# Start-up reordering: first K round early, state scan interleaved with the remaining K rounds

A Trainium2 kernel in raw Bass, reviewed for correctness before it was run.

## The reference

~~~python
import numpy as np
import jax
import jax.numpy as jnp
def _softmax(x, axis=-1):
    return jax.nn.softmax(x, axis=axis)
def _gelu(x):
    return jax.nn.gelu(x, approximate=True)
def _silu(x):
    return jax.nn.silu(x)
def _sigmoid(x):
    return jax.nn.sigmoid(x)
def _layernorm(x, axis=-1, eps=1e-05):
    m = jnp.mean(x, axis=axis, keepdims=True)
    v = jnp.var(x, axis=axis, keepdims=True)
    return (x - m) / jnp.sqrt(v + eps)
def _scatter_add(tgt, idx, src, axis=0):
    return tgt.at[idx].add(src)
def _segment_sum(src, seg, n):
    return jax.ops.segment_sum(src, seg, n)
kernel_name = 'mk_adaln_ffn_d1_seqx_r2_647b9e'
def setup_inputs(seed: int=0):
    np.random.seed(seed)
    _w = jnp.asarray
    def _rec_inputs():
        import jax
        import jax.numpy as jnp
        _rk = jax.random.key(seed)
        x = -0.0003929 + 0.9999 * jax.random.normal(jax.random.fold_in(_rk, 1), (32, 128, 2048), jnp.float32)
        _lenS = 128 - jax.random.randint(jax.random.fold_in(_rk, 7), (32,), 0, max(1, 128 // 4) + 1, jnp.int32)
        _lenS2 = 128 - jax.random.randint(jax.random.fold_in(_rk, 8), (32,), 0, max(1, 128 // 4) + 1, jnp.int32)
        itok_B_78_3631 = jax.random.randint(jax.random.fold_in(_rk, 11), (32,), 78, 1816, jnp.int32)
        return (x, itok_B_78_3631)
    x, itok_B_78_3631 = _rec_inputs()
    def _L0_cond_setup():
        import math
        import jax, jax.numpy as jnp
        import numpy as np
        B, H, N, L = (16, 128, 64, 2048)
        DT_MIN, DT_MAX = (0.001, 0.1)
        def _get_kernel(log_dt, C, log_A_real, A_imag, length):
            dt = jnp.exp(log_dt)
            Cc = C[..., 0] + 1j * C[..., 1]
            A = -jnp.exp(log_A_real) + 1j * A_imag
            dtA = A * dt[:, None]
            Ct = Cc * (jnp.exp(dtA) - 1.0) / A
            P = dtA[:, :, None] * jnp.arange(length, dtype=jnp.float32)
            K = 2.0 * jnp.einsum('hn,hnl->hl', Ct, jnp.exp(P)).real
            return K
        key = jax.random.key(seed)
        ks = jax.random.split(key, 5)
        u = jax.random.normal(ks[0], (B, H, L), dtype=jnp.float32)
        log_dt = jax.random.uniform(ks[1], (H,), dtype=jnp.float32) * (math.log(DT_MAX) - math.log(DT_MIN)) + math.log(DT_MIN)
        C = jax.random.normal(ks[2], (H, N, 2), dtype=jnp.float32)
        log_A_real = jnp.log(0.5 * jnp.ones((H, N), dtype=jnp.float32))
        A_imag = math.pi * jnp.broadcast_to(jnp.arange(N, dtype=jnp.float32), (H, N))
        D = jax.random.normal(ks[3], (H,), dtype=jnp.float32)
        length = jax.random.randint(ks[4], (B,), 1, L + 1, dtype=jnp.int32)
        return {'u': u, 'log_dt': log_dt, 'C': C, 'log_A_real': log_A_real, 'A_imag': A_imag, 'D': D, 'length': length}
    _L0_cond_all = _L0_cond_setup()
    _L0_cond_in = {k: v for k, v in _L0_cond_all.items() if k in ('log_dt', 'C', 'log_A_real', 'A_imag', 'D')}
    del _L0_cond_all
    def _L0_ffn_setup():
        import jax, jax.numpy as jnp
        import numpy as np
        H = 2048
        I = 1024
        SWIGLU_LIMIT = 10.0
        QMAX = 127.0
        def _quantize_weight(w):
            s = jnp.maximum(jnp.max(jnp.abs(w), axis=1) / QMAX, 1e-08)
            q = jnp.clip(jnp.round(w / s[:, None]), -QMAX, QMAX)
            return (q.astype(jnp.float32), s.astype(jnp.float32))
        def _dynamic_quant(x, inv_smooth):
            xs = x.astype(jnp.float32) * inv_smooth
            scale = jnp.maximum(jnp.max(jnp.abs(xs), axis=-1, keepdims=True) / QMAX, 1e-08)
            q = jnp.clip(jnp.round(xs / scale), -QMAX, QMAX)
            return (q, scale)
        def _quant_gemm(q, x_scale, w_q, w_scale):
            acc = q @ w_q.T
            return acc * x_scale * w_scale[None, :]
        key = jax.random.key(seed)
        ks = jax.random.split(key, 4)
        x = jax.random.normal(ks[0], (2, 2048, H), dtype=jnp.float32)
        w_gate, s_wgate = _quantize_weight(jax.random.normal(ks[1], (I, H)) * 0.02)
        w_up, s_wup = _quantize_weight(jax.random.normal(ks[2], (I, H)) * 0.02)
        w_down, s_wdown = _quantize_weight(jax.random.normal(ks[3], (H, I)) * 0.02)
        inv_gate = jnp.ones((H,), jnp.float32)
        inv_up = jnp.ones((H,), jnp.float32)
        inv_inter = jnp.ones((I,), jnp.float32)
        return {'x': x, 'w_gate': w_gate, 's_wgate': s_wgate, 'w_up': w_up, 's_wup': s_wup, 'w_down': w_down, 's_wdown': s_wdown, 'inv_gate': inv_gate, 'inv_up': inv_up, 'inv_inter': inv_inter}
    _L0_ffn_all = _L0_ffn_setup()
    _L0_ffn_in = {k: v for k, v in _L0_ffn_all.items() if k in ('w_gate', 's_wgate', 'w_up', 's_wup', 'w_down', 's_wdown', 'inv_gate', 'inv_up', 'inv_inter')}
    del _L0_ffn_all
    return {'x': x, 'itok_B_78_3631': itok_B_78_3631, 'L0_cond_log_dt': _L0_cond_in['log_dt'], 'L0_cond_C': _L0_cond_in['C'], 'L0_cond_log_A_real': _L0_cond_in['log_A_real'], 'L0_cond_A_imag': _L0_cond_in['A_imag'], 'L0_cond_D': _L0_cond_in['D'], 'L0_ffn_w_gate': _L0_ffn_in['w_gate'], 'L0_ffn_s_wgate': _L0_ffn_in['s_wgate'], 'L0_ffn_w_up': _L0_ffn_in['w_up'], 'L0_ffn_s_wup': _L0_ffn_in['s_wup'], 'L0_ffn_w_down': _L0_ffn_in['w_down'], 'L0_ffn_s_wdown': _L0_ffn_in['s_wdown'], 'L0_ffn_inv_gate': _L0_ffn_in['inv_gate'], 'L0_ffn_inv_up': _L0_ffn_in['inv_up'], 'L0_ffn_inv_inter': _L0_ffn_in['inv_inter']}
def reference(x, itok_B_78_3631, L0_cond_log_dt, L0_cond_C, L0_cond_log_A_real, L0_cond_A_imag, L0_cond_D, L0_ffn_w_gate, L0_ffn_s_wgate, L0_ffn_w_up, L0_ffn_s_wup, L0_ffn_w_down, L0_ffn_s_wdown, L0_ffn_inv_gate, L0_ffn_inv_up, L0_ffn_inv_inter):
    import jax
    import jax.numpy as jnp
    def _L0_cond_ref(u, log_dt, C, log_A_real, A_imag, D, length):
        import math
        import jax, jax.numpy as jnp
        import numpy as np
        B, H, N, L = (16, 128, 64, 2048)
        DT_MIN, DT_MAX = (0.001, 0.1)
        def _get_kernel(log_dt, C, log_A_real, A_imag, length):
            dt = jnp.exp(log_dt)
            Cc = C[..., 0] + 1j * C[..., 1]
            A = -jnp.exp(log_A_real) + 1j * A_imag
            dtA = A * dt[:, None]
            Ct = Cc * (jnp.exp(dtA) - 1.0) / A
            P = dtA[:, :, None] * jnp.arange(length, dtype=jnp.float32)
            K = 2.0 * jnp.einsum('hn,hnl->hl', Ct, jnp.exp(P)).real
            return K
        Bq, Hq, Lq = u.shape
        K = _get_kernel(log_dt, C, log_A_real, A_imag, Lq)
        n = 2 * Lq
        kf = jnp.fft.rfft(K, n=n)
        uf = jnp.fft.rfft(u, n=n)
        y = jnp.fft.irfft(uf * kf[None], n=n)[..., :Lq]
        y = y + u * D[:, None]
        mask = (jnp.arange(Lq)[None, :] < length[:, None]).astype(u.dtype)
        return y * mask[:, None, :]
    def _L0_ffn_ref(x, w_gate, s_wgate, w_up, s_wup, w_down, s_wdown, inv_gate, inv_up, inv_inter):
        import jax, jax.numpy as jnp
        import numpy as np
        H = 2048
        I = 1024
        SWIGLU_LIMIT = 10.0
        QMAX = 127.0
        def _quantize_weight(w):
            s = jnp.maximum(jnp.max(jnp.abs(w), axis=1) / QMAX, 1e-08)
            q = jnp.clip(jnp.round(w / s[:, None]), -QMAX, QMAX)
            return (q.astype(jnp.float32), s.astype(jnp.float32))
        def _dynamic_quant(x, inv_smooth):
            xs = x.astype(jnp.float32) * inv_smooth
            scale = jnp.maximum(jnp.max(jnp.abs(xs), axis=-1, keepdims=True) / QMAX, 1e-08)
            q = jnp.clip(jnp.round(xs / scale), -QMAX, QMAX)
            return (q, scale)
        def _quant_gemm(q, x_scale, w_q, w_scale):
            acc = q @ w_q.T
            return acc * x_scale * w_scale[None, :]
        orig_shape = x.shape
        x_flat = x.reshape(-1, H).astype(jnp.bfloat16)
        qg, sg = _dynamic_quant(x_flat, inv_gate)
        qu, su = _dynamic_quant(x_flat, inv_up)
        gate_out = _quant_gemm(qg, sg, w_gate, s_wgate)
        up_out = _quant_gemm(qu, su, w_up, s_wup)
        inter = jax.nn.silu(gate_out) * up_out
        inter = jnp.clip(inter, -SWIGLU_LIMIT, SWIGLU_LIMIT).astype(jnp.bfloat16)
        qi, si = _dynamic_quant(inter, inv_inter)
        out = _quant_gemm(qi, si, w_down, s_wdown)
        return out.reshape(orig_shape)
    x = x + _L0_ffn_ref(_L0_cond_ref(x, L0_cond_log_dt, L0_cond_C, L0_cond_log_A_real, L0_cond_A_imag, L0_cond_D, itok_B_78_3631), L0_ffn_w_gate, L0_ffn_s_wgate, L0_ffn_w_up, L0_ffn_s_wup, L0_ffn_w_down, L0_ffn_s_wdown, L0_ffn_inv_gate, L0_ffn_inv_up, L0_ffn_inv_inter)
    return x
_drawn_inputs = setup_inputs
def setup_inputs(seed=0):
    import zlib
    import numpy as np
    out = dict(_drawn_inputs(seed))
    spreads = {'L0_cond_log_A_real': (-0.6931471824645996, 0.2),
     'L0_ffn_inv_gate': (1.0, 0.2),
     'L0_ffn_inv_up': (1.0, 0.2),
     'L0_ffn_inv_inter': (1.0, 0.2)}
    factors = {}
    for name, (base, spread) in spreads.items():
        noise = np.random.default_rng([zlib.crc32(name.encode()), seed]).standard_normal(out[name].shape)
        drawn = base * np.exp(spread * noise) if base else spread * noise
        out[name] = jnp.asarray(drawn.astype(out[name].dtype))
    for name, factor in factors.items():
        out[name] = (out[name] * factor).astype(out[name].dtype)
    return out
~~~

## The kernel before

This version passed the check below.

Parts that the change does not touch are left out, as marked.

~~~python
import math
import concourse.bass as bass
from concourse import mybir
from contextlib import ExitStack
F32 = mybir.dt.float32
BF16 = mybir.dt.bfloat16
F16 = mybir.dt.float16
I32 = mybir.dt.int32
U8 = mybir.dt.uint8
ALU = mybir.AluOpType
ACT = mybir.ActivationFunctionType
AX = mybir.AxisListType
B, H, L = 32, 128, 2048
INNER = 1024
P = 128
NB = L // P
CPG = P // B
GROUPS = H // CPG
COLS = NB * B
MODES = 64
SUPER = 2 * P
STATES = L // SUPER - 1
SCOLS = STATES * B
STEPS = 3
SPLITS = ((0, 6), (1, 5), (2, 4), (4, 7))
KIN = INNER // P
QMAX = 127.0
ROUND = 1.5 * 2.0 ** 23
KSCALE = 128.0
LIMIT = 10.0
IN_STEPS = 9
PAD = P
KROW = PAD + SUPER
NPOW = 11
LOG_C, NC_E = 5, 32
NC_F = SUPER // NC_E
ROUND_H = 512 // NC_E
K_ROUNDS = H // ROUND_H
GROW_H = 96
FIRST_H = 2 * CPG
W_P1, W_P2, W_LAM, W_E1, W_E2, W_ALL = 0, 5, 10, 16, 24, 32
TWO_PI = 2.0 * math.pi
C1 = 6.28125
C2 = 0.0019350051879882812
C3 = TWO_PI - C1 - C2
LN2_HI = 0.693359375
LN2_LO = math.log(2.0) - LN2_HI
def program(nc, x_tok, x_conv, lens, log_dt, c_ri, log_ar, a_im, d_row, w_gate, s_gate, w_up, s_up,
            w_down, s_down, inv_gate, inv_up, inv_inter, out):
    ctx = ExitStack()
    with ctx:
        def sb(name, shape, dt):
            return ctx.enter_context(nc.sbuf_tensor(name, shape, dt))
        def ps(name, shape, dt):
            return ctx.enter_context(nc.psum_tensor(name, shape, dt))
        def sem(name):
            return ctx.enter_context(nc.semaphore(name))
        kpad = nc.dram_tensor("kpad", (H, 2, KROW), F16, kind="Internal")
        z_dram = nc.dram_tensor("z_dram", (P, H * NC_E), F32, kind="Internal")
        e_dram = nc.dram_tensor("e_dram", (P, H * 2 * NC_F), F32, kind="Internal")
        lam_dram = nc.dram_tensor("lam_dram", (P, GROUPS, 2 * 2 * STEPS * CPG), F16, kind="Internal")
# ... lines 62 to 103 left out
        hup = xs[:, 0, INNER:L]
        hb = xs[:, 0, INNER:INNER + INNER // 2].bitcast(BF16)
        qi = xs[:, 0, INNER + INNER // 2:L].bitcast(BF16)
        xsi = hgate
        qiT = tab_t[:, 0:2, :, :].rearrange("p a b c -> p (a b c)").bitcast(BF16).rearrange("p (k t) -> p k t", t=P)
        halfpi = sb("halfpi", [P, 1], F32)
        room = wd[:, :, :].rearrange("p a b -> p (a b)").bitcast(F32)
        z_all = room.rearrange("p (f h c) -> p f h c", f=2, h=H)
        grow_t = xs[:, :, :].rearrange("p f (h c) -> p f h c", h=H)
        grow_s = inv_gu[:, 1, :].rearrange("p (f h c) -> p f h c", f=2, h=H)
        win = xs[:, :, :].rearrange("p f l -> p (f l)").rearrange("p (w k n) -> p w k n", k=2, n=MODES)
        win_f = xo[:, 0:L // 2].rearrange("p (w k n) -> p w k n", k=2, n=MODES)
        z32 = xo[:, L // 2:L].rearrange("p (a r n) -> p a r n", r=2, n=MODES)
        e_all = inv_gu[:, 0, :].rearrange("p (h e a) -> p h e a", e=2, a=NC_F)
        zb = sw_d[:, 0:2 * (NPOW + 1) * MODES].rearrange("p (k r n) -> p k r n", r=2, n=MODES)
        nz = NPOW * MODES
        qf = q[:, :, :].rearrange("p a b -> p (a b)").bitcast(F32)
        qTf = qT[:, :, :, :].rearrange("p a b c -> p (a b c)").bitcast(F32)
        pw_x, pw_t = qf[:, 0:nz], qf[:, nz:2 * nz]
        pw_n, pw_f = qTf[:, 0:nz], qTf[:, nz:2 * nz]
        pw_a, pw_w, pw_m, pw_q = (room[:, k * nz:(k + 1) * nz] for k in range(4))
        zt_p = qf[:, 0:10 * H].rearrange("p (w h) -> p w h", h=H)
        zt_f = qTf[:, 0:NC_F * H].rearrange("p (w h) -> p w h", h=H)
# ... lines 127 to 179 left out
        wf_ready = sem("wf_ready")
        we_raw = sem("we_raw")
        we_ready = sem("we_ready")
        turned = sem("turned")
        moved_p = sem("moved_p")
        moved_e = sem("moved_e")
        moved_f = sem("moved_f")
        lam16_ready = sem("lam16_ready")
        lam_out = sem("lam_out")
        z_ready = sem("z_ready")
        z_one = sem("z_one")
        z_out = sem("z_out")
        z_rest = sem("z_rest")
        e_out = sem("e_out")
        k_done = sem("k_done")
        k_fixed = sem("k_fixed")
        k_hi = sem("k_hi")
        k_lo = sem("k_lo")
        k_out = [sem(f"k_out{s}") for s in range(2)]
        mask_ready = sem("mask_ready")
# ... lines 200 to 249 left out
        def parts(i):
            if not is_int(i):
                return True, True, True, True
            return i < GROUPS, i + 1 < GROUPS, 1 <= i <= GROUPS, i >= 2
        def iterations(engine, one):
            for i in range(3):
                one(i)
            with engine.Fori(3, GROUPS - 1) as i:
                one(i)
            for i in range(GROUPS - 1, GROUPS + 2):
                one(i)
        def grow(engine, then, ready, hs):
            m = hs.stop - hs.start
            for k in range(LOG_C):
                n = 2 ** k
                lo, hi = slice(0, n), slice(n, 2 * n)
                room = grow_s if k < LOG_C - 1 else grow_t
                p1 = zt_p[:, k, hs].unsqueeze(2).to_broadcast([P, m, n])
                p2 = zt_p[:, LOG_C + k, hs].unsqueeze(2).to_broadcast([P, m, n])
                if k == LOG_C - 1:
                    engine.wait_ge(turned, 10)
                for f in range(2):
                    engine.tensor_tensor(out=z_all[:, f, hs, hi], in0=z_all[:, f, hs, lo], in1=p1, op=ALU.mult)
                    last = engine.tensor_tensor(out=room[:, f, hs, lo], in0=z_all[:, 1 - f, hs, lo], in1=p2,
                                                op=ALU.mult)
                then(last)
                engine.tensor_tensor(out=z_all[:, 0, hs, hi], in0=z_all[:, 0, hs, hi], in1=room[:, 0, hs, lo],
                                     op=ALU.add)
                last = engine.tensor_tensor(out=z_all[:, 1, hs, hi], in0=z_all[:, 1, hs, hi], in1=room[:, 1, hs, lo],
                                            op=ALU.subtract)
                if k < LOG_C - 1:
                    then(last)
            last.then_inc(ready, 1)
        def entry(k):
            at = W_LAM + k
            return turn_ps[at // 4][:, P * (at % 4):P * (at % 4) + P].rearrange("p (g c) -> p g c", c=CPG)
        @block.sync
        def _(sp):
            sp.dma_start(ea[:, 0:1], log_dt.rearrange("(h o) -> h o", o=1)).then_inc(par_in, 16)
            sp.dma_start(ea[:, 1:1 + MODES], log_ar).then_inc(par_in, 16)
            sp.dma_start(ai, a_im).then_inc(par_in, 16)
            sp.dma_start(cin, c_ri).then_inc(par_in, 16)
            sp.dma_start(drow, d_row.rearrange("(o h) -> o h", o=1)).then_inc(drow_in, 16)
            sp.dma_start(len_t, lens.partition_broadcast(P)).then_inc(len_in, 16)
            sp.wait_ge(zero_set, 1)
            sp.dma_start(kp[:, :, 0:PAD], zero).then_inc(zero_out, 16)
            sp.wait_ge(lam16_ready, 2)
            sp.dma_start(ld, lam16).then_inc(lam_out, 16)
            sp.wait_ge(we_ready, 1)
            sp.wait_ge(wf_ready, 1)
            for row, src in ((inv_i, inv_inter), (sw_g, s_gate), (sw_u, s_up), (sw_d, s_down)):
                sp.dma_start(row[:, :], src.partition_broadcast(P)).then_inc(tab_in, 16)
            sp.wait_ge(moved_e, 4)
            sp.dma_start(ed, e_all.rearrange("p h e a -> p (h e a)")).then_inc(e_out, 16)
            sp.wait_ge(z_ready, 2)
            za = z_all[:, 0, :, :].rearrange("p h c -> p (h c)")
            sp.dma_start(zd[:, 0:FIRST_H * NC_E], za[:, 0:FIRST_H * NC_E]).then_inc(z_out, 16)
            sp.wait_ge(mask_ready, 1)
            def load_x(g, c):
                if not (is_int(g) and g == 0 and c == 0):
                    if c == 0:
                        sp.wait_ge(u_lo, CPG * g - 1)
                    elif c == 2:
                        sp.wait_ge(u_lo, CPG * g + 1)
                    elif not (is_int(g) and g < 2):
                        sp.wait_ge(qT_done, 4 * g - 6)
                    elif g == 1:
# ... lines 317 to 322 left out
            def load_z(g):
                for rows, f, p0 in ((slice(0, P), 0, 0), (slice(0, 64), 1, 64), (slice(64, P), 1, 0)):
                    sp.dma_start(zs[rows, f, :, :].rearrange("p h c -> p (h c)"),
                                 bass.AP(z_dram, g * (CPG * NC_E) + p0 * H * NC_E,
                                         [[H * NC_E, rows.stop - rows.start], [1, CPG * NC_E]])).then_inc(zs_in, 16)
                sp.dma_start(es[:, :, :, :].rearrange("p h e a -> p (h e a)"),
                             bass.AP(e_dram, g * (CPG * 2 * NC_F), [[2 * H * NC_F, P], [1, CPG * 2 * NC_F]])
# ... lines 330 to 332 left out
            def one(i):
# ... lines 334 to 338 left out
                if state:
                    load_x(i + 1, 0)
                    load_x(i + 1, 1)
                    load_x(i + 1, 3)
                    load_x(i + 1, 2)
                    if down:
                        sp.wait_ge(dn_done, 4 * (i - 2) + 4)
                    else:
                        sp.wait_ge(conv_done, CPG * i + 4)
                    load_t(i + 1)
                    if not (is_int(i) and i + 2 >= GROUPS):
                        sp.wait_ge(d_step, 2 * (i + 2))
                        load_z(i + 2)
                        sp.wait_ge(lam_ready, 2 * STEPS * (i + 2))
                        load_lam(i + 2)
                if is_int(i) and i == GROUPS + 1:
                    for n in range(4):
                        sp.wait_ge(o_ready, 4 * (i - 2) + n + 1)
                        part = slice(512 * n, 512 * n + 512)
                        sp.dma_start(out[i - 2, :, part], xo[:, part]).then_inc(o_out, 16)
                elif down:
                    sp.wait_ge(o_ready, 4 * (i - 2) + 4)
                    sp.dma_start(out[i - 2, :, :], xo[:, :]).then_inc(o_out, 16)
            for c in (0, 1, 3):
                load_x(0, c)
            sp.wait_ge(lam_out, 16)
            load_lam(0)
            sp.wait_ge(z_out, 16)
            sp.wait_ge(e_out, 16)
            sp.wait_ge(zs_in, 64)
            for row, src in ((inv_gu[:, 0, :], inv_gate), (inv_gu[:, 1, :], inv_up)):
                sp.dma_start(row, src.partition_broadcast(P)).then_inc(tab_in, 16)
            for t in range(0, K_ROUNDS, 2):
                sp.wait_ge(k_hi, t + 2)
                sp.wait_ge(k_lo, t + 2)
                rows = slice(ROUND_H * t, ROUND_H * t + 2 * ROUND_H)
                for g in range(2):
                    sp.dma_start(kp[rows, g, PAD:KROW].rearrange("h (a c) -> a h c", c=NC_E),
                                 k_st[0:NC_F, g, rows, :]).then_inc(k_out[min(t, 1)], 16)
            load_x(0, 2)
            sp.wait_ge(k_out[0], 32)
            sp.wait_ge(zero_out, 16)
            load_t(0)
            sp.dma_start(zd[:, FIRST_H * NC_E:H * NC_E], za[:, FIRST_H * NC_E:H * NC_E]).then_inc(z_rest, 16)
            sp.wait_ge(d_step, 2)
            load_z(1)
            sp.wait_ge(lam_ready, 2 * STEPS)
            load_lam(1)
            sp.wait_ge(z_rest, 16)
            sp.wait_ge(k_out[1], 32 * (K_ROUNDS // 2 - 1))
            for i in range(3):
                one(i)
# ... lines 391 to 396 left out
        def _(pool):
# ... lines 398 to 428 left out
            parts_done = [0]
            def turn_c(ins):
                parts_done[0] += 1
                ins.then_inc(cplx, 1)
                pool.wait_ge(cplx, parts_done[0])
            def product(dst_r, dst_i, a_r, a_i, b_r, b_i, m):
# ... lines 435 to 437 left out
                pool.tensor_tensor(out=t2, in0=a_r, in1=b_i, op=ALU.mult)
                turn_c(pool.tensor_tensor(out=t3, in0=a_i, in1=b_r, op=ALU.mult))
                pool.tensor_tensor(out=dst_r, in0=t0, in1=t1, op=ALU.subtract)
                turn_c(pool.tensor_tensor(out=dst_i, in0=t2, in1=t3, op=ALU.add))
            pool.wait_ge(zb_ready, 1)
            for a, k in ((1, 5), (2, 6), (4, 7)):
                last = pool.tensor_scalar(z32[:, a, :, :], zb[:, k, :, :], 1.0, 1.0, ALU.mult, ALU.mult)
            turn_c(last)
            for a, m, k in ((3, 1, 2), (5, 3, 4)):
                src = z32[:, 1:1 + m, :, :]
                mul = z32[:, k, :, :].unsqueeze(1).to_broadcast([P, m, 2, MODES])
                product(z32[:, a:a + m, 0, :], z32[:, a:a + m, 1, :], src[:, :, 0, :], src[:, :, 1, :],
                        mul[:, :, 0, :], mul[:, :, 1, :], m)
            for ready, v, dst_r, dst_i, raw in (
                    (g_ready, zb[:, NPOW, :, :], win_f[:, :, 0, :], win_f[:, :, 1, :], wf_raw),
                    (r_ready, root, win[:, W_E1:W_E2, 0, :], win[:, W_E2:W_ALL, 1, :], we_raw)):
                pool.wait_ge(ready, 1)
                mul = v.unsqueeze(1).to_broadcast([P, NC_F - 1, 2, MODES])
                product(dst_r[:, 1:NC_F, :], dst_i[:, 1:NC_F, :], z32[:, 1:NC_F, 0, :], z32[:, 1:NC_F, 1, :],
                        mul[:, :, 0, :], mul[:, :, 1, :], NC_F - 1)
                pool.tensor_scalar(dst_r[:, 0, :], v[:, 0, :], 1.0, 1.0, ALU.mult, ALU.mult)
                pool.tensor_scalar(dst_i[:, 0, :], v[:, 1, :], 1.0, 1.0, ALU.mult, ALU.mult).then_inc(raw, 1)
            pool.wait_ge(z_one, 1)
            grow(pool, turn_c, z_ready, slice(GROW_H, H))
            def make_d(g, first):
                pool.wait_ge(zs_in, 64 * g + 64)
                if not first:
                    pool.wait_ge(s_done, CPG * g)
                for f, dst in ((0, d32), (1, d32b)):
                    if f and not first:
                        pool.wait_ge(step_done, STEPS * g)
                    pool.tensor_tensor(out=dst, in0=zs[:, f, :, :].unsqueeze(2).to_broadcast([P, CPG, NC_F, NC_E]),
                                       in1=es[:, :, f, :].unsqueeze(3).to_broadcast([P, CPG, NC_F, NC_E]),
                                       op=ALU.mult).then_inc(d_step, 1)
                pool.wait_ge(d_step, 2 * g + 2)
                pool.tensor_tensor(out=d32, in0=d32, in1=d32b, op=ALU.add).then_inc(d_ready, 1)
            def low_part(g, c):
                pool.wait_ge(u_hi, CPG * g + c + 1)
                pool.tensor_tensor(out=u[:, c, 1, :], in0=x_at[c], in1=u[:, c, 0, :], op=ALU.subtract).then_inc(u_lo, 1)
            def rotation(g, j, v):
                if j == 0 and v == 0:
                    pool.wait_ge(ls_in, 16 * g + 16)
                    pool.wait_ge(d_ready, g + 1)
# ... lines 481 to 521 left out
            pool.wait_ge(z_rest, 16)
            pool.wait_ge(k_done, K_ROUNDS)
            group(1)
            with pool.Fori(2, GROUPS) as g:
                group(g)
        @block.scalar
        def _(act):
# ... lines 529 to 544 left out
            for t in range(3):
                act.wait_ge(turned, t + 1)
                n = min(4, W_LAM - 4 * t)
                act.activation(zt_p[:, 4 * t:4 * t + n, :], turn_ps[t][:, 0:P * n].rearrange("p (w h) -> p w h", h=H),
                               ACT.Copy).then_inc(moved_p, 1)
            for n in range(2):
                act.wait_ge(m_ready, n + 1)
                act.activation(sm[11 + n], sm[10], ACT.Sqrt).then_inc(m_root, 1)
                if n == 0:
                    act.wait_ge(turned, 4)
                    for k in range(2 * STEPS):
                        last = act.activation(lam_parts[:, 0, k // 2, k % 2, :, :], entry(k), ACT.Copy)
# ... lines 557 to 562 left out
            for t in (8, 9):
                act.wait_ge(turned, t - 3)
                act.activation(zt_f[:, 4 * (t - 8):4 * (t - 8) + 4, :], turn_ps[t].rearrange("p (w h) -> p w h", h=H),
                               ACT.Copy).then_inc(moved_f, 1)
            for t in range(4, 8):
                act.wait_ge(turned, t + 3)
                e, a = (t - 4) // 2, 4 * (t % 2)
                act.activation(e_all[:, :, e, a:a + 4].rearrange("p h a -> p a h"),
                               turn_ps[t].rearrange("p (a h) -> p a h", h=H), ACT.Copy).then_inc(moved_e, 1)
            def high_c(g):
                act.wait_ge(d_ready, g + 1)
                if is_int(g) and g == 0:
# ... lines 575 to 578 left out
            def turned_b(g):
                for n in range(2):
                    act.wait_ge(bT_done, 2 * g + n + 1)
                    act.activation(tab_b[:, 2 * n:2 * n + 2, :, :].rearrange("p a b c -> p (a b c)"),
                                   s_16[:, 1024 * n:1024 * n + 1024], ACT.Copy).then_inc(tb_ready, 1)
            def high_part(g, c, first=False):
                act.wait_ge(x_in[c], 16 * (g + 1) if c % 2 else 32 * g + 16 + 8 * c)
                if not first:
                    act.wait_ge(conv_done, CPG * g - CPG + c + 1)
                act.activation(u[:, c, 0, :], x_at[c], ACT.Copy).then_inc(u_hi, 1)
            def high_states(g, n):
                a, b = SPLITS[n]
                if n == 0:
# ... lines 592 to 594 left out
                else:
                    act.wait_ge(step_done, STEPS * g + n)
                act.activation(xst[:, 0, :, B * a:B * b], s_ps[:, :, B * a:B * b], ACT.Copy,
                               scale=sign[:, 0:1]).then_inc(x_hi, 1)
            def one(i):
# ... lines 600 to 622 left out
                if state:
                    high_states(i + 1, 2)
                if gu:
                    act.wait_ge(g_scaled, 2 * i - 1)
# ... lines 627 to 631 left out
                if state:
                    high_states(i + 1, 3)
                if gu:
                    act.wait_ge(g_scaled, 2 * i)
                    act.activation(hgate[:, 512:1024], hgate[:, 512:1024], ACT.Silu).then_inc(silu_done, 1)
                if conv:
                    for n in range(4):
                        act.wait_ge(qT_done, 4 * i + n + 1)
                        bank = tp_ps[:, n, :] if n < 2 else s_bf[:, n - 2, :]
                        act.activation(qT[:, n // 2, 8 * (n % 2):8 * (n % 2) + 8, :].rearrange("p k t -> p (k t)"),
                                       bank, ACT.Copy).then_inc(qT_sb, 1)
            act.wait_ge(zb_ready, 1)
            act.wait_ge(r_ready, 1)
            for t in range(K_ROUNDS):
                if t == 4:
                    high_part(0, 0, True)
                if t == 5:
                    high_c(0)
                if t == 6:
                    high_part(0, 1, True)
                act.wait_ge(k_fixed, t + 1)
                act.activation(k_st[0:NC_F, 0, ROUND_H * t:ROUND_H * t + ROUND_H, :].rearrange("p h c -> p (h c)"),
                               k_ps[t % len(k_ps)][0:NC_F, :], ACT.Copy).then_inc(k_hi, 1)
            turned_b(0)
            high_part(0, 2, True)
            high_part(0, 3, True)
            for n in range(4):
                high_states(0, n)
            iterations(act, one)
        @block.vector
        def _(dve):
            steps = [0]
            def then(ins):
                steps[0] += 1
                ins.then_inc(prep, 1)
                dve.wait_ge(prep, steps[0])
            def exp_of(dst, x, t, n, f, r):
                then(dve.tensor_scalar(x, x, -87.0, 88.0, ALU.max, ALU.min))
                then(dve.tensor_scalar(t, x, 1.0 / math.log(2.0), ROUND, ALU.mult, ALU.add))
                then(dve.tensor_scalar(n, t, -ROUND, None, ALU.add))
                then(dve.scalar_tensor_tensor(out=f, in0=n, scalar=-LN2_HI, in1=x, op0=ALU.mult, op1=ALU.add))
                then(dve.scalar_tensor_tensor(out=f, in0=n, scalar=-LN2_LO, in1=f, op0=ALU.mult, op1=ALU.add))
                then(dve.tensor_scalar(t.bitcast(I32), n, 127.0, None, ALU.add))
                then(dve.tensor_scalar(t.bitcast(I32), t.bitcast(I32), 23, None, ALU.logical_shift_left))
                then(dve.tensor_scalar(r, f, 1.0 / math.factorial(7), None, ALU.mult))
                for k in range(6, 0, -1):
                    then(dve.scalar_tensor_tensor(out=r, in0=r, scalar=1.0 / math.factorial(k), in1=f,
                                                  op0=ALU.add, op1=ALU.mult))
                then(dve.scalar_tensor_tensor(out=dst, in0=r, scalar=1.0, in1=t, op0=ALU.add, op1=ALU.mult))
            dve.memset(sign[0:64, :], 1.0)
            dve.memset(sign[64:P, :], -1.0)
# ... lines 683 to 685 left out
            dt = ea[:, 0:1]
            dve.tensor_scalar(ar, ea[:, 1:n1], -1.0, None, ALU.mult).then_inc(dt_ready, 1)
            dve.wait_ge(dt_ready, 1)
            px = pw_x.rearrange("p (k n) -> p k n", n=MODES)
# ... lines 690 to 733 left out
            then(dve.tensor_tensor(out=t0, in0=gzi, in1=gzi, op=ALU.mult))
            dve.tensor_tensor(out=arg, in0=arg, in1=t0, op=ALU.add).then_inc(m_ready, 1)
            def newton(x):
                then(dve.tensor_scalar(x, x, 1e-18, None, ALU.max))
# ... lines 738 to 745 left out
            then(dve.tensor_tensor(out=t0, in0=t0, in1=root0, op=ALU.add))
            dve.tensor_scalar(arg, t0, 0.5, None, ALU.mult).then_inc(m_ready, 1)
            dve.wait_ge(m_root, 2)
            newton(root1)
            ra, rb, rd, pos = root1, sm[4], sm[6], sm[7]
            then(dve.tensor_scalar(ra, ra, 1e-18, None, ALU.max))
            then(dve.reciprocal(t1, ra))
            dve.tensor_scalar(pos, gzr, 0.0, None, ALU.is_ge)
            then(dve.scalar_tensor_tensor(out=rb, in0=gzi, scalar=0.5, in1=t1, op0=ALU.mult, op1=ALU.mult))
            then(dve.tensor_tensor(out=rd, in0=ra, in1=rb, op=ALU.subtract))
            then(dve.tensor_tensor(out=rd, in0=rd, in1=pos, op=ALU.mult))
            dve.tensor_tensor(out=root[:, 0, :], in0=rb, in1=rd, op=ALU.add)
            then(dve.tensor_tensor(out=root[:, 1, :], in0=ra, in1=rd, op=ALU.subtract))
            dve.memset(amax[:, :], 0.0).then_inc(r_ready, 1)
# ... lines 760 to 764 left out
            dve.wait_ge(lam16_ready, 1)
            for k in range(2 * STEPS):
                j, f = k // 2, k % 2
                last = dve.tensor_tensor(out=lam_parts[:, 1, j, f, :, :], in0=entry(k), in1=lam_parts[:, 0, j, f, :, :],
                                         op=ALU.subtract)
            last.then_inc(lam16_ready, 1)
            dve.wait_ge(moved_p, 3)
            dve.memset(z_all[0:64, 0, :, 0], 1.0)
            dve.memset(z_all[64:P, 0, :, 0], 0.0)
            dve.memset(z_all[0:64, 1, :, 0], 0.0)
            then(dve.memset(z_all[64:P, 1, :, 0], 1.0))
            dve.memset(amax[:, :], 0.0).then_inc(z_one, 1)
            grow(dve, then, z_ready, slice(0, GROW_H))
            dve.wait_ge(moved_e, 4)
            dve.wait_ge(z_ready, 2)
            dve.tensor_copy(zs[:, :, :, :], z_all[:, :, 0:CPG, :])
            dve.tensor_copy(es[:, :, :, :], e_all[:, 0:CPG, :, :]).then_inc(zs_in, 64)
            def low_k(t):
                hs = slice(ROUND_H * t, ROUND_H * t + ROUND_H)
                dve.wait_ge(k_hi, t + 1)
                dve.tensor_tensor(out=k_st[0:NC_F, 1, hs, :].rearrange("p h c -> p (h c)"),
                                  in0=k_ps[t % len(k_ps)][0:NC_F, :],
                                  in1=k_st[0:NC_F, 0, hs, :].rearrange("p h c -> p (h c)"),
                                  op=ALU.subtract).then_inc(k_lo, 1)
            dve.wait_ge(drow_in, 16)
            then(dve.tensor_scalar(drow, drow, KSCALE, None, ALU.mult))
            for t in range(K_ROUNDS):
                bank, hs = k_ps[t % len(k_ps)], slice(ROUND_H * t, ROUND_H * t + ROUND_H)
                dve.wait_ge(k_done, t + 1)
                first = bank[0:1, :].rearrange("p (h c) -> p h c", c=NC_E)[:, :, 0]
                dve.tensor_tensor(out=first, in0=first, in1=drow[:, hs], op=ALU.add).then_inc(k_fixed, 1)
                if t:
                    low_k(t - 1)
            low_k(K_ROUNDS - 1)
            def low_states(g, n):
                a, b = SPLITS[n]
                dve.wait_ge(x_hi, 4 * g + n + 1)
                dve.scalar_tensor_tensor(out=xst[:, 1, :, B * a:B * b], in0=s_ps[:, :, B * a:B * b],
                                         scalar=sign[:, 0:1], in1=xst[:, 0, :, B * a:B * b], op0=ALU.mult,
                                         op1=ALU.subtract).then_inc(x_lo, 1)
            def y_rows(i, c):
                dve.wait_ge(conv_done, CPG * i + c + 1)
                if c == 0 and not (is_int(i) and i == 0):
                    dve.wait_ge(qT_done, 4 * i)
                dve.scalar_tensor_tensor(out=y[:, :, c, :], in0=y_ps[:, c % 2, :].rearrange("p (i b) -> p i b", b=B),
                                         scalar=1.0 / KSCALE, in1=mask[:, :].rearrange("p (i b) -> p i b", b=B),
                                         op0=ALU.mult, op1=ALU.mult).then_inc(y_ready, 1)
            def scaled(i, g):
                for half in range(2):
                    part = slice(L // 2 * half, L // 2 * half + L // 2)
                    dve.wait_ge(yT_done, 2 * i + half + 1)
                    last = dve.tensor_tensor(out=xs[:, g, part], in0=tp_ps[:, half, :], in1=inv_gu[:, g, part],
                                             op=ALU.mult)
                last.then_inc(xs_ready, 1)
            def largest(i, g):
                dve.wait_ge(xs_ready, 2 * i + g + 1)
                dve.tensor_reduce(amax[:, g:g + 1], xs[:, g, :], axis=AX.X, op=ALU.max,
                                  apply_absolute_value=True).then_inc(amax_ready, 1)
            def rounded(i, g):
                n = 2 * i + g + 1
# ... lines 825 to 830 left out
                dve.tensor_scalar(xs[:, g, :], xs[:, g, :], rs[:, g:g + 1], ROUND, ALU.mult,
                                  ALU.add).then_inc(t_ready, 1)
            def result(o, n):
                part = slice(512 * n, 512 * n + 512)
# ... lines 835 to 840 left out
                dve.tensor_tensor(out=xo[:, part], in0=mm_ps[:, n % 2, :], in1=xo[:, part],
                                  op=ALU.add).then_inc(o_ready, 1)
            def gate(m, n):
                part = slice(512 * n, 512 * n + 512)
# ... lines 845 to 864 left out
            def one(i):
# ... lines 866 to 868 left out
                if down:
                    dve.wait_ge(in_step, IN_STEPS * (i - 2) + 6)
                    dve.tensor_reduce(amax_i[:, :], xsi, axis=AX.X, op=ALU.max,
                                      apply_absolute_value=True).then_inc(in_step, 1)
                if conv:
                    y_rows(i, 1)
                if down:
# ... lines 876 to 880 left out
                    dve.wait_ge(in_step, IN_STEPS * m + 9)
                    dve.tensor_scalar(xsi, xsi, rs_i[:, 0:1], ROUND, ALU.mult, ALU.add).then_inc(ti_ready, 1)
                if conv:
                    y_rows(i, 2)
# ... lines 885 to 902 left out
                if state:
                    low_states(i + 1, 0)
                if conv:
                    rounded(i, 0)
                if state:
                    low_states(i + 1, 1)
                if gu:
                    if conv:
# ... lines 911 to 916 left out
                if state:
                    low_states(i + 1, 2)
                if gu:
                    up(i - 1, 0)
                    gate(i - 1, 1)
                if state:
                    low_states(i + 1, 3)
                if gu:
                    inner(i - 1, 0)
                    up(i - 1, 1)
                    inner(i - 1, 1)
            for n in range(4):
                low_states(0, n)
            dve.wait_ge(tab_in, 16 * 6)
            dve.wait_ge(k_out[0], 32)
            dve.wait_ge(k_out[1], 32 * (K_ROUNDS // 2 - 1))
            for i in range(2):
                one(i)
            one(2)
            with dve.Fori(3, GROUPS - 1) as i:
                one(i)
            for i in range(GROUPS - 1, GROUPS + 2):
                one(i)
        @block.tensor
        def _(pe):
            def turn(t, src):
                for k in range(4):
                    last = pe.transpose(turn_ps[t][:, P * k:P * k + P], src[:, k, :, :].rearrange("p k n -> p (k n)"),
                                        identf)
                last.then_inc(turned, 1)
            pe.wait_ge(id_step, 10)
            pe.wait_ge(wp_ready, 1)
# ... lines 949 to 951 left out
            pe.wait_ge(moved_p, 3)
            pe.wait_ge(lam16_ready, 2)
            for t in (8, 9):
                turn(t, win_f[:, 4 * (t - 8):4 * (t - 8) + 4, :, :])
            pe.wait_ge(we_ready, 2)
            for t in range(4, 8):
                turn(t, win[:, 4 * t:4 * t + 4, :, :])
            pe.wait_ge(moved_f, 2)
            pe.wait_ge(moved_e, 4)
            pe.wait_ge(z_ready, 2)
            for t in range(K_ROUNDS):
                if t >= len(k_ps):
                    pe.wait_ge(k_lo, t - len(k_ps) + 1)
                for k in range(ROUND_H):
                    h = ROUND_H * t + k
                    last = pe.matmul(k_ps[t % len(k_ps)][0:NC_F, NC_E * k:NC_E * k + NC_E], zt_f[:, :, h],
                                     z_all[:, 0, h, :], start=True, stop=True)
                last.then_inc(k_done, 1)
            PARTS = ((0, 0), (0, 1), (1, 0))
            def blocks(ap, first, count):
                return ap.rearrange("p (k f b) -> p k f b", f=2, b=B)[:, first // 2:first // 2 + count, first % 2, :]
            def turn_b(g):
                pe.wait_ge(c_lo, g + 1)
                if not (is_int(g) and g < 2):
                    pe.wait_ge(qT_sb, 4 * g - 4)
                if not (is_int(g) and g == 0):
                    pe.wait_ge(x_lo, 4 * g)
                for c in range(CPG):
# ... lines 980 to 986 left out
            def states(g, c):
# ... lines 988 to 990 left out
                for odd in range(2):
                    for w, v in PARTS:
                        last = pe.matmul(s_ps[:, c, 0:SCOLS].rearrange("p (k b) -> p k b", b=B),
                                         tab_b[:, c, w, P * odd:P * odd + P], blocks(u[:, c, v, :], odd, STATES),
                                         start=(c % 2 == 0 and odd == 0 and w == 0 and v == 0),
                                         stop=(odd == 1 and w == 1), skip_group_check=True)
                last.then_inc(s_done, 1)
            def double(g, n):
                pe.wait_ge(lam_ready, 2 * (STEPS * g + n + 1))
                pe.wait_ge(x_lo, 4 * g + n + 1)
                d = 2 ** n
# ... lines 1002 to 1028 left out
            def one(i):
# ... lines 1030 to 1069 left out
                for n in range(4):
                    if gu:
# ... lines 1072 to 1082 left out
                        last.then_inc(gu_done, 1)
                    if state and n < STEPS:
                        double(i + 1, n)
                if conv:
                    for n in range(4):
                        if n == 0:
                            pe.wait_ge(q_ready, 2 * i + 2)
                            pe.wait_ge(xs_ready, 2 * i + 2)
                        if n == 2 and state:
                            pe.wait_ge(x_lo, 4 * i + 8)
                        for k in range(8):
                            blk = 8 * (n % 2) + k
                            bank = tp_ps[:, n, P * k:P * k + P] if n < 2 else s_bf[:, n - 2, P * k:P * k + P]
                            last = pe.transpose(bank, q[:, n // 2, P * blk:P * blk + P], ident[:, :])
                        last.then_inc(qT_done, 1)
            turn_b(0)
            pe.wait_ge(k_lo, K_ROUNDS)
            for c in range(CPG):
                states(0, c)
            for n in range(STEPS):
                double(0, n)
            pe.wait_ge(mask_ready, 1)
            iterations(pe, one)
def kernel(x, itok_B_78_3631, L0_cond_log_dt, L0_cond_C, L0_cond_log_A_real, L0_cond_A_imag, L0_cond_D,
           L0_ffn_w_gate, L0_ffn_s_wgate, L0_ffn_w_up, L0_ffn_s_wup, L0_ffn_w_down, L0_ffn_s_wdown,
           L0_ffn_inv_gate, L0_ffn_inv_up, L0_ffn_inv_inter):
    import numpy as np
    import concourse.bacc as bacc
    from concourse.bass_utils import run_bass_kernel_spmd
    x = np.asarray(x)
# ... lines 1113 to 1124 left out
    args = {k: nc.dram_tensor(k, a.shape, mybir.dt.from_np(a.dtype), kind="ExternalInput").ap()
            for k, a in data.items()}
    out = nc.dram_tensor("out", (GROUPS, P, L), F32, kind="ExternalOutput").ap()
# ... lines 1128 to 1132 left out
~~~

## The change

The change shortens the serial start-up before the main loop. The power table for the first 16 channels is grown on its own in a small scratch (`grow_0`) and announced by `z_first`, so the first z store, the first K round and group 0's tables can begin while the remaining channels are still growing. K rounds 4 to 7 then run between group 0's state matmuls and its doubling steps, on PE, ACT and DVE alike. The input loads and the split of channels between VectorE and GpSimd are adjusted to match.

~~~diff
--- before.py
+++ after.py
@@ -35,9 +35,9 @@
 LOG_C, NC_E = 5, 32
 NC_F = SUPER // NC_E
 ROUND_H = 512 // NC_E
 K_ROUNDS = H // ROUND_H
-GROW_H = 96
+GROW_H = 112
 FIRST_H = 2 * CPG
 W_P1, W_P2, W_LAM, W_E1, W_E2, W_ALL = 0, 5, 10, 16, 24, 32
 TWO_PI = 2.0 * math.pi
 C1 = 6.28125
@@ -109,8 +109,9 @@
         halfpi = sb("halfpi", [P, 1], F32)
         room = wd[:, :, :].rearrange("p a b -> p (a b)").bitcast(F32)
         z_all = room.rearrange("p (f h c) -> p f h c", f=2, h=H)
         grow_t = xs[:, :, :].rearrange("p f (h c) -> p f h c", h=H)
+        grow_0 = inv_gu[:, 1, 0:ROUND_H * NC_E].rearrange("p (f h c) -> p f h c", f=2, h=ROUND_H)
         grow_s = inv_gu[:, 1, :].rearrange("p (f h c) -> p f h c", f=2, h=H)
         win = xs[:, :, :].rearrange("p f l -> p (f l)").rearrange("p (w k n) -> p w k n", k=2, n=MODES)
         win_f = xo[:, 0:L // 2].rearrange("p (w k n) -> p w k n", k=2, n=MODES)
         z32 = xo[:, L // 2:L].rearrange("p (a r n) -> p a r n", r=2, n=MODES)
@@ -185,8 +186,9 @@
         moved_e = sem("moved_e")
         moved_f = sem("moved_f")
         lam16_ready = sem("lam16_ready")
         lam_out = sem("lam_out")
+        z_first = sem("z_first")
         z_ready = sem("z_ready")
         z_one = sem("z_one")
         z_out = sem("z_out")
         z_rest = sem("z_rest")
@@ -257,18 +259,15 @@
             with engine.Fori(3, GROUPS - 1) as i:
                 one(i)
             for i in range(GROUPS - 1, GROUPS + 2):
                 one(i)
-        def grow(engine, then, ready, hs):
+        def grow(engine, then, hs, steps, room, ready=None):
             m = hs.stop - hs.start
-            for k in range(LOG_C):
+            for k in steps:
                 n = 2 ** k
                 lo, hi = slice(0, n), slice(n, 2 * n)
-                room = grow_s if k < LOG_C - 1 else grow_t
                 p1 = zt_p[:, k, hs].unsqueeze(2).to_broadcast([P, m, n])
                 p2 = zt_p[:, LOG_C + k, hs].unsqueeze(2).to_broadcast([P, m, n])
-                if k == LOG_C - 1:
-                    engine.wait_ge(turned, 10)
                 for f in range(2):
                     engine.tensor_tensor(out=z_all[:, f, hs, hi], in0=z_all[:, f, hs, lo], in1=p1, op=ALU.mult)
                     last = engine.tensor_tensor(out=room[:, f, hs, lo], in0=z_all[:, 1 - f, hs, lo], in1=p2,
                                                 op=ALU.mult)
@@ -276,11 +275,12 @@
                 engine.tensor_tensor(out=z_all[:, 0, hs, hi], in0=z_all[:, 0, hs, hi], in1=room[:, 0, hs, lo],
                                      op=ALU.add)
                 last = engine.tensor_tensor(out=z_all[:, 1, hs, hi], in0=z_all[:, 1, hs, hi], in1=room[:, 1, hs, lo],
                                             op=ALU.subtract)
-                if k < LOG_C - 1:
+                if ready is not None and k == steps[-1]:
+                    last.then_inc(ready, 1)
+                else:
                     then(last)
-            last.then_inc(ready, 1)
         def entry(k):
             at = W_LAM + k
             return turn_ps[at // 4][:, P * (at % 4):P * (at % 4) + P].rearrange("p (g c) -> p g c", c=CPG)
         @block.sync
@@ -300,9 +300,9 @@
             for row, src in ((inv_i, inv_inter), (sw_g, s_gate), (sw_u, s_up), (sw_d, s_down)):
                 sp.dma_start(row[:, :], src.partition_broadcast(P)).then_inc(tab_in, 16)
             sp.wait_ge(moved_e, 4)
             sp.dma_start(ed, e_all.rearrange("p h e a -> p (h e a)")).then_inc(e_out, 16)
-            sp.wait_ge(z_ready, 2)
+            sp.wait_ge(z_first, 1)
             za = z_all[:, 0, :, :].rearrange("p h c -> p (h c)")
             sp.dma_start(zd[:, 0:FIRST_H * NC_E], za[:, 0:FIRST_H * NC_E]).then_inc(z_out, 16)
             sp.wait_ge(mask_ready, 1)
             def load_x(g, c):
@@ -358,25 +358,27 @@
                         sp.dma_start(out[i - 2, :, part], xo[:, part]).then_inc(o_out, 16)
                 elif down:
                     sp.wait_ge(o_ready, 4 * (i - 2) + 4)
                     sp.dma_start(out[i - 2, :, :], xo[:, :]).then_inc(o_out, 16)
-            for c in (0, 1, 3):
-                load_x(0, c)
+            load_x(0, 0)
+            sp.wait_ge(z_ready, 2)
+            load_x(0, 1)
+            load_x(0, 3)
             sp.wait_ge(lam_out, 16)
             load_lam(0)
             sp.wait_ge(z_out, 16)
             sp.wait_ge(e_out, 16)
             sp.wait_ge(zs_in, 64)
             for row, src in ((inv_gu[:, 0, :], inv_gate), (inv_gu[:, 1, :], inv_up)):
                 sp.dma_start(row, src.partition_broadcast(P)).then_inc(tab_in, 16)
+            load_x(0, 2)
             for t in range(0, K_ROUNDS, 2):
                 sp.wait_ge(k_hi, t + 2)
                 sp.wait_ge(k_lo, t + 2)
                 rows = slice(ROUND_H * t, ROUND_H * t + 2 * ROUND_H)
                 for g in range(2):
                     sp.dma_start(kp[rows, g, PAD:KROW].rearrange("h (a c) -> a h c", c=NC_E),
                                  k_st[0:NC_F, g, rows, :]).then_inc(k_out[min(t, 1)], 16)
-            load_x(0, 2)
             sp.wait_ge(k_out[0], 32)
             sp.wait_ge(zero_out, 16)
             load_t(0)
             sp.dma_start(zd[:, FIRST_H * NC_E:H * NC_E], za[:, FIRST_H * NC_E:H * NC_E]).then_inc(z_rest, 16)
@@ -457,9 +459,11 @@
                         mul[:, :, 0, :], mul[:, :, 1, :], NC_F - 1)
                 pool.tensor_scalar(dst_r[:, 0, :], v[:, 0, :], 1.0, 1.0, ALU.mult, ALU.mult)
                 pool.tensor_scalar(dst_i[:, 0, :], v[:, 1, :], 1.0, 1.0, ALU.mult, ALU.mult).then_inc(raw, 1)
             pool.wait_ge(z_one, 1)
-            grow(pool, turn_c, z_ready, slice(GROW_H, H))
+            grow(pool, turn_c, slice(GROW_H, H), range(LOG_C - 1), grow_s)
+            pool.wait_ge(turned, 10)
+            grow(pool, turn_c, slice(GROW_H, H), range(LOG_C - 1, LOG_C), grow_t, z_ready)
             def make_d(g, first):
                 pool.wait_ge(zs_in, 64 * g + 64)
                 if not first:
                     pool.wait_ge(s_done, CPG * g)
@@ -641,23 +645,28 @@
                         act.activation(qT[:, n // 2, 8 * (n % 2):8 * (n % 2) + 8, :].rearrange("p k t -> p (k t)"),
                                        bank, ACT.Copy).then_inc(qT_sb, 1)
             act.wait_ge(zb_ready, 1)
             act.wait_ge(r_ready, 1)
-            for t in range(K_ROUNDS):
-                if t == 4:
-                    high_part(0, 0, True)
-                if t == 5:
-                    high_c(0)
-                if t == 6:
-                    high_part(0, 1, True)
+            def high_k(t):
                 act.wait_ge(k_fixed, t + 1)
                 act.activation(k_st[0:NC_F, 0, ROUND_H * t:ROUND_H * t + ROUND_H, :].rearrange("p h c -> p (h c)"),
                                k_ps[t % len(k_ps)][0:NC_F, :], ACT.Copy).then_inc(k_hi, 1)
+            high_k(0)
+            high_part(0, 0, True)
+            high_c(0)
+            high_k(1)
+            high_part(0, 1, True)
+            high_k(2)
+            high_k(3)
             turned_b(0)
             high_part(0, 2, True)
             high_part(0, 3, True)
-            for n in range(4):
+            high_states(0, 0)
+            for t, n in ((4, 1), (6, 2)):
+                high_k(t)
+                high_k(t + 1)
                 high_states(0, n)
+            high_states(0, 3)
             iterations(act, one)
         @block.vector
         def _(dve):
             steps = [0]
@@ -773,13 +782,19 @@
             dve.memset(z_all[64:P, 0, :, 0], 0.0)
             dve.memset(z_all[0:64, 1, :, 0], 0.0)
             then(dve.memset(z_all[64:P, 1, :, 0], 1.0))
             dve.memset(amax[:, :], 0.0).then_inc(z_one, 1)
-            grow(dve, then, z_ready, slice(0, GROW_H))
+            grow(dve, then, slice(0, ROUND_H), range(LOG_C), grow_0, z_first)
+            grow(dve, then, slice(ROUND_H, GROW_H), range(LOG_C - 1), grow_s)
             dve.wait_ge(moved_e, 4)
-            dve.wait_ge(z_ready, 2)
+            dve.wait_ge(z_first, 1)
             dve.tensor_copy(zs[:, :, :, :], z_all[:, :, 0:CPG, :])
             dve.tensor_copy(es[:, :, :, :], e_all[:, 0:CPG, :, :]).then_inc(zs_in, 64)
+            def fix_k(t):
+                first = k_ps[t % len(k_ps)][0:1, :].rearrange("p (h c) -> p h c", c=NC_E)[:, :, 0]
+                dve.wait_ge(k_done, t + 1)
+                dve.tensor_tensor(out=first, in0=first, in1=drow[:, ROUND_H * t:ROUND_H * t + ROUND_H],
+                                  op=ALU.add).then_inc(k_fixed, 1)
             def low_k(t):
                 hs = slice(ROUND_H * t, ROUND_H * t + ROUND_H)
                 dve.wait_ge(k_hi, t + 1)
                 dve.tensor_tensor(out=k_st[0:NC_F, 1, hs, :].rearrange("p h c -> p (h c)"),
@@ -787,16 +802,11 @@
                                   in1=k_st[0:NC_F, 0, hs, :].rearrange("p h c -> p (h c)"),
                                   op=ALU.subtract).then_inc(k_lo, 1)
             dve.wait_ge(drow_in, 16)
             then(dve.tensor_scalar(drow, drow, KSCALE, None, ALU.mult))
-            for t in range(K_ROUNDS):
-                bank, hs = k_ps[t % len(k_ps)], slice(ROUND_H * t, ROUND_H * t + ROUND_H)
-                dve.wait_ge(k_done, t + 1)
-                first = bank[0:1, :].rearrange("p (h c) -> p h c", c=NC_E)[:, :, 0]
-                dve.tensor_tensor(out=first, in0=first, in1=drow[:, hs], op=ALU.add).then_inc(k_fixed, 1)
-                if t:
-                    low_k(t - 1)
-            low_k(K_ROUNDS - 1)
+            fix_k(0)
+            dve.wait_ge(turned, 10)
+            grow(dve, then, slice(ROUND_H, GROW_H), range(LOG_C - 1, LOG_C), grow_t, z_ready)
             def low_states(g, n):
                 a, b = SPLITS[n]
                 dve.wait_ge(x_hi, 4 * g + n + 1)
                 dve.scalar_tensor_tensor(out=xst[:, 1, :, B * a:B * b], in0=s_ps[:, :, B * a:B * b],
@@ -924,10 +934,20 @@
                 if gu:
                     inner(i - 1, 0)
                     up(i - 1, 1)
                     inner(i - 1, 1)
-            for n in range(4):
+            for t in range(1, 4):
+                fix_k(t)
+                low_k(t - 1)
+            low_k(3)
+            low_states(0, 0)
+            for t, n in ((4, 1), (6, 2)):
+                fix_k(t)
+                fix_k(t + 1)
+                low_k(t)
+                low_k(t + 1)
                 low_states(0, n)
+            low_states(0, 3)
             dve.wait_ge(tab_in, 16 * 6)
             dve.wait_ge(k_out[0], 32)
             dve.wait_ge(k_out[1], 32 * (K_ROUNDS // 2 - 1))
             for i in range(2):
@@ -957,17 +977,21 @@
             for t in range(4, 8):
                 turn(t, win[:, 4 * t:4 * t + 4, :, :])
             pe.wait_ge(moved_f, 2)
             pe.wait_ge(moved_e, 4)
-            pe.wait_ge(z_ready, 2)
-            for t in range(K_ROUNDS):
+            def make_k(t):
                 if t >= len(k_ps):
                     pe.wait_ge(k_lo, t - len(k_ps) + 1)
                 for k in range(ROUND_H):
                     h = ROUND_H * t + k
                     last = pe.matmul(k_ps[t % len(k_ps)][0:NC_F, NC_E * k:NC_E * k + NC_E], zt_f[:, :, h],
                                      z_all[:, 0, h, :], start=True, stop=True)
                 last.then_inc(k_done, 1)
+            pe.wait_ge(z_first, 1)
+            make_k(0)
+            pe.wait_ge(z_ready, 2)
+            for t in range(1, 4):
+                make_k(t)
             PARTS = ((0, 0), (0, 1), (1, 0))
             def blocks(ap, first, count):
                 return ap.rearrange("p (k f b) -> p k f b", f=2, b=B)[:, first // 2:first // 2 + count, first % 2, :]
             def turn_b(g):
@@ -1095,13 +1119,18 @@
                             bank = tp_ps[:, n, P * k:P * k + P] if n < 2 else s_bf[:, n - 2, P * k:P * k + P]
                             last = pe.transpose(bank, q[:, n // 2, P * blk:P * blk + P], ident[:, :])
                         last.then_inc(qT_done, 1)
             turn_b(0)
-            pe.wait_ge(k_lo, K_ROUNDS)
             for c in range(CPG):
                 states(0, c)
-            for n in range(STEPS):
-                double(0, n)
+            make_k(4)
+            make_k(5)
+            double(0, 0)
+            make_k(6)
+            make_k(7)
+            double(0, 1)
+            double(0, 2)
+            pe.wait_ge(k_lo, K_ROUNDS)
             pe.wait_ge(mask_ready, 1)
             iterations(pe, one)
 def kernel(x, itok_B_78_3631, L0_cond_log_dt, L0_cond_C, L0_cond_log_A_real, L0_cond_A_imag, L0_cond_D,
            L0_ffn_w_gate, L0_ffn_s_wgate, L0_ffn_w_up, L0_ffn_s_wup, L0_ffn_w_down, L0_ffn_s_wdown,
~~~

## The check

The check is the build for the chip, then a run in the instruction-level simulator with its race detector on. The run must end, and the outputs must be finite and agree with the reference within bounds. The ways it can end:

A. it passes
B. a data race: two accesses to the same memory (SBUF, PSUM or DRAM) that nothing orders, a PSUM bank conflict among them
C. a semaphore race: a wait that different increments can meet, or an increment or clear that is not ordered with a wait and can change what the wait sees
D. deadlock or hang: instructions wait on each other for ever, whether the build finds the cycle, the simulator stops, or the run times out
E. NaN or inf turns up in an output or on the way
F. wrong values: finite, but they differ from the reference by more than the check allows
G. a read of memory that was never written or still holds another tile's data, or an access out of bounds
H. the build refuses the kernel: no space, an operand or instruction that the hardware rules do not allow, or a check of the builder such as low-precision accumulation
I. the chip stops the program with an error

## The review, before the run

**z_all and its readers.** DVE grows h 0..15 and increments `z_first`. It grows 16..111 in two calls, and Pool grows 112..127; each of those two increments `z_ready` once, so `wait_ge(z_ready, 2)` means both.
- `make_k(0)` reads h 0..15 and the first z store reads h 0..7 (`FIRST_H` = 8). The `zs` copy reads h 0..3 after `wait_ge(z_first, 1)`.
- Rounds 1 to 7 follow `z_ready` 2.

**Scratch.**
- `grow_0` covers floats 0..511 of `inv_gu[:, 1]`. DVE's `grow_s` covers 128..895 and 1152..1919, and Pool's covers 896..1023 and 1920..2047. Pool is disjoint from both.
- `grow_t` lies in `xs`, which also holds `win`. Both engines wait `turned` 10 before using it.
- `inv_gu[:, 1]` is reloaded only after SP has passed `z_ready` 2.

**Least trusted place.** The first `grow` ends with `z_first` and no DVE wait. Its last add and subtract read `grow_0` floats 0..511. Two instructions after the subtract, `grow_s[:, 0, 16:112, 0:1]` writes floats from 128 up. This is write-after-read on one in-order engine. The hazard that the Trainium skill's VectorE page documents is read-after-write, and every such case here is covered by `then` or by `wait_ge(z_first, 1)`. A detector that also demands a semaphore here would report a race.

**k_st.** Its definition is not shown. Its size and DVE's `k_out` waits before `one(0)` suggest that it lies over `xs`.
- If so, `high_k(0)` writes the bytes of h 0..15, while `grow_t` now uses only h 16 and up.
- `high_k(1)` and every later write follow `z_ready` 2 through PE, `k_done` and `k_fixed`.
- The `win` reads precede `make_k(0)` in PE order.

**x slots.**
- c = 1 and 3 wait on `qT_done` in the loop, so they probably lie in `q`, over `zt_p`. They now load after `z_ready` 2, when growth has finished reading `zt_p`.
- The earlier `load_x(0, 0)` still follows SP's `wait_ge(mask_ready, 1)`.
- `load_x(0, 2)` had to move ahead of the K stores, because `states(0, 2)` now precedes `make_k(4)`. It waits `u_lo` 1, which depends on `high_k(0)`, `high_part(0, 0)`, `high_c(0)` and Pool, not on the K stores.

**PSUM.**
- The earlier version ran `turn_b(0)` into the `s_ps` banks while the last K rounds were still being read, with no `k_lo` wait. The K banks therefore exclude the `s_ps` banks, and interleaving states, doubling and K rounds does not collide.
- With four K banks, `make_k(4..7)` wait `k_lo` 1..4. DVE supplies these before `low_states(0, 0)`.
- The final `wait_ge(k_lo, K_ROUNDS)` still precedes the main loop's use of those banks.
- `start=True` on a K bank does not clear bits in the `s_ps` banks.

**Deadlock trace.**
- PE: K0, K1..3, turn, states, K4, K5, double 0, K6, K7, double 1, double 2.
- ACT: hi0, x0, c, hi1, x1, hi2, hi3, tables, x2, x3, state 0, hi4, hi5, state 1, hi6, hi7, state 2, state 3.
- DVE: fix0, last grow step, fix1, lo0, fix2, lo1, fix3, lo2, lo3, state 0, fix4, fix5, lo4, lo5, state 1, fix6, fix7, lo6, lo7, states 2 and 3.
- Each wait is met by an earlier entry. `fix_k(3)` needs `k_hi` 2 through `low_k(1)`; ACT gives it after `d_ready`, which needs only Pool's growth and the `zs` copy. Double 1 needs `x_lo` 2, which follows `step_done` 1.
- Pool waits for `k_done` 8 only after group 0, and group 0's relative order is unchanged.

**Counts.** `k_hi`, `k_lo`, `k_fixed` and `k_done` still rise in round order to 8. `k_out` receives 32 and 96, as waited. `zs_in` receives 64 first.

**Numerics and shapes.** The arithmetic is unchanged. `grow_0` holds 2·16·16 = 512 floats, and step 4 uses n = 16, which fits. `grow_s` is used for n up to 8, which fits.

**Residual risk.** The hidden wait in `high_c(0)` and unseen aliases of `c`, `d32` and `tab_b`, which are now written earlier.

A 0.68, B 0.19, C 0.02, D 0.05, E 0.01, F 0.02, G 0.01, H 0.01, I 0.01

Forecast: A

## The result

The version failed with a data race.

~~~text
RaceCondition: Single-core race (core 0)
WRITE(inv_gu) without proper synchronization with prior op READ(inv_gu) which is DVE instruction #138, but this WRITE is only synchronized with DVE instructions through #137.
Prior Instruction I-1156 : DVE TensorTensor wait:S[prep]>=84 out=[dt.float32@wd_set+16:[[8192, 128], [32, 16], [1, 16]]] in=[dt.float32@wd_set+16:[[8192, 128], [32, 16], [1, 16]], dt.float32@inv_gu_set+2048:[[4096, 128], [1, 256]]] op=AluOpType.add 
Current Instruction I-1159 : DVE TensorTensor out=[dt.float32@inv_gu_set+2176:[[4096, 128], [8, 96]]] in=[dt.float32@wd_set+4608:[[8192, 128], [32, 96]], dt.float32@q_set+656:[[2048, 128], [1, 96]]] op=AluOpType.mult 
~~~

## The repair

A later version passed the same check. Against the failing version:

~~~diff
--- before.py
+++ after.py
@@ -778,21 +778,21 @@
                                          op=ALU.subtract)
             last.then_inc(lam16_ready, 1)
             dve.wait_ge(moved_p, 3)
             dve.memset(z_all[0:64, 0, :, 0], 1.0)
             dve.memset(z_all[64:P, 0, :, 0], 0.0)
             dve.memset(z_all[0:64, 1, :, 0], 0.0)
             then(dve.memset(z_all[64:P, 1, :, 0], 1.0))
             dve.memset(amax[:, :], 0.0).then_inc(z_one, 1)
             grow(dve, then, slice(0, ROUND_H), range(LOG_C), grow_0, z_first)
+            dve.wait_ge(z_first, 1)
             grow(dve, then, slice(ROUND_H, GROW_H), range(LOG_C - 1), grow_s)
             dve.wait_ge(moved_e, 4)
-            dve.wait_ge(z_first, 1)
             dve.tensor_copy(zs[:, :, :, :], z_all[:, :, 0:CPG, :])
             dve.tensor_copy(es[:, :, :, :], e_all[:, 0:CPG, :, :]).then_inc(zs_in, 64)
             def fix_k(t):
                 first = k_ps[t % len(k_ps)][0:1, :].rearrange("p (h c) -> p h c", c=NC_E)[:, :, 0]
                 dve.wait_ge(k_done, t + 1)
                 dve.tensor_tensor(out=first, in0=first, in1=drow[:, ROUND_H * t:ROUND_H * t + ROUND_H],
                                   op=ALU.add).then_inc(k_fixed, 1)
             def low_k(t):
                 hs = slice(ROUND_H * t, ROUND_H * t + ROUND_H)
~~~

## Why

**The two instructions.** The reader in the message, I-1156, takes `inv_gu_set+2048:[[4096, 128], [1, 256]]`. Offset 2048 is the start of `inv_gu[:, 1]`, and 256 = 16 channels × n = 16. This is the `ALU.add` of the last step (k = 4) of `grow(dve, then, slice(0, ROUND_H), range(LOG_C), grow_0, z_first)`, reading `grow_0` plane f = 0.

The writer, I-1159, writes `inv_gu_set+2176:[[4096, 128], [8, 96]]`. 2176 − 2048 = 128 = 16 × 8, which is h = 16 in `grow_s`, where each channel has 8 floats. The 96 elements are h 16..111 at n = 1. Its inputs agree: 4608 = 4096 + 16·32 is `z_all[:, 1, 16, 0]`, and 656 = 5·128 + 16 is `zt_p` row `LOG_C + 0` at h = 16. So it is the f = 0 scratch product at k = 0 of the next call, `grow(dve, then, slice(ROUND_H, GROW_H), range(LOG_C - 1), grow_s)`.

**The overlap.** The writer touches floats 128, 136, …, 888 of `inv_gu[:, 1]`. The first 16 of these (128..248) lie in the add's read of 0..255. The next 32 (256..504) lie in the range 256..511 that the subtract I-1157 reads. The slices `0:ROUND_H` and `ROUND_H:GROW_H` are disjoint in h, but the two views have different strides per channel, so they are not disjoint in memory.

**The missing wait.** I-1156 itself waits `S[prep]>=84`, set by the last product before it. That orders DVE through #137, and the add is #138. The helper ends the call with:

`if ready is not None and k == steps[-1]:`
`    last.then_inc(ready, 1)`

This increments `z_first` but puts no wait on DVE. The next call starts with no wait, and its second instruction overwrites part of the scratch. `dve.wait_ge(z_first, 1)` exists, but only after that whole call. In the version before, each engine's only unwaited step was the last one of its single `grow`, and no further `grow` followed on that engine.

**The repair.** The inserted `dve.wait_ge(z_first, 1)` between the two `grow` calls removes the fault. The increment sits on the subtract, the last reader of `grow_0`, and the run that passed shows that the detector accepts it as covering the add as well. It supplies real ordering rather than hiding a report.

Deleting the later `dve.wait_ge(z_first, 1)` is tidying. The wait now stands earlier in the same queue, so the `zs` copy is still behind it. Nothing else changed, so this check found no second fault in the rest of the rewrite.

**Not settled.** The tool stopped at the add. That the same product also overwrites floats the subtract reads follows from the arithmetic only; no report names it. Giving `grow_0` memory outside the floats that DVE's `grow_s` writes would also remove this overlap (not run).

## On a chip

Harm on a chip is not shown. The Trainium skill's VectorE page measures stale same-engine reads after writes when no semaphore stands between, and says that one intervening op removed it; here the order is write after read, with I-1158 between the subtract and the writer, and the PSUM page calls VectorE's queue strict FIFO. Real damage therefore looks unlikely, but no page states that an unwaited write after read on VectorE is safe.

## The review in hindsight

The review found the exact place. It named the float ranges, the two `grow` calls and the missing wait, and called it the least trusted place. It then chose A, giving B 0.19.

The step that went wrong is: "This is write-after-read on one in-order engine. The hazard that the Trainium skill's VectorE page documents is read-after-write". It measured the code against what is documented to fail on silicon, while the check is a simulator run "with its race detector on", and letter B asks only whether anything orders the two accesses. It left the deciding question open in "A detector that also demands a semaphore here would report a race."

The code leaned towards B. Inside `grow`, every step except the closing one of a call given `ready` ends in `then(last)`, so within one call a wait stands between a step that reads the scratch and the next that overwrites it. The new branch drops that wait at the end of the first DVE call, where a second call on the same engine reuses overlapping scratch. The review's own words, that the first `grow` ends with `z_first` and no DVE wait, already say that no semaphore separates the add from the product; it closed the suspicion with program order, not with a line of code.

## What to carry to other kernels

When one call of a helper becomes several calls on the same engine, look at how the helper ends: a final step that signals a semaphore its own engine does not wait on leaves no semaphore between its reads and the next call's writes, unless another wait before those writes covers it. Check scratch views by address, because disjoint index slices of views with different strides can overlap. In this run the race detector did not accept program order for a write after read on the same VectorE queue, so check whether a semaphore wait stands between the two.
